# A change to a kernel

A Trainium2 kernel in raw Bass. Each change is traced through the code before it is run; then its result is given, and at the end why.

## The inputs

The reference program's inputs, by name, type and shape:

~~~text
x: float32 [4, 1024, 256]
ctx_1024: float32 [4, 154, 256]
fside_BxSxS2_0: float32 [4, 1024, 154]
L0_attn_cons_vec: float32 [16]
L0_attn_Wq: float32 [256, 256]
L0_attn_bq: float32 [256]
L0_attn_Wk: float32 [256, 256]
L0_attn_bk: float32 [256]
L0_attn_Wv: float32 [256, 256]
L0_attn_bv: float32 [256]
L0_attn_cg_W: float32 [256, 16]
L0_attn_cg_b: float32 [16]
L0_attn_am_W: float32 [16, 16]
L0_attn_am_b: float32 [16]
L0_attn_ca_Win: float32 [256, 768]
L0_attn_ca_bin: float32 [768]
L0_attn_ca_Wout: float32 [256, 256]
L0_attn_ca_bout: float32 [256]
L0_attn_mc_Win: float32 [256, 768]
L0_attn_mc_bin: float32 [768]
L0_attn_mc_Wout: float32 [256, 256]
L0_attn_mc_bout: float32 [256]
L0_attn_Wo: float32 [256, 256]
L0_attn_bo: float32 [256]
L0_xattn_Wq: float32 [256, 256]
L0_xattn_bq: float32 [256]
L0_xattn_Wk: float32 [256, 256]
L0_xattn_bk: float32 [256]
L0_xattn_Wv: float32 [256, 256]
L0_xattn_bv: float32 [256]
L0_xattn_Wo: float32 [256, 256]
L0_xattn_bo: float32 [256]
L0_xattn_distance_scaling: float32 []
L0_ffn_gate_w: float32 [256, 8]
L0_ffn_w_gate: float32 [8, 256, 512]
L0_ffn_w_up: float32 [8, 256, 512]
L0_ffn_w_down: float32 [8, 512, 256]
L0_ffn_ws_gate: float32 [256, 512]
L0_ffn_ws_up: float32 [256, 512]
L0_ffn_ws_down: float32 [512, 256]
~~~

## The kernel

This version passes the check below. Parts that the changes do not touch are left out, as marked.

~~~python
from collections import namedtuple
from contextlib import ExitStack
import concourse.bass as bass
from concourse import mybir
F32 = mybir.dt.float32
FR = mybir.dt.float32r
U32 = mybir.dt.uint32
I32 = mybir.dt.int32
BF = mybir.dt.bfloat16
ALU = mybir.AluOpType
ACT = mybir.ActivationFunctionType
AX = mybir.AxisListType
P = 128
B = 4
S = 1024
H = 256
KH = H // P
TOK = B * S
CH = 512
NT = CH // P
CPB = S // CH
NCH = TOK // CH
# ... lines 23 to 36 left out
NE = 8
# ... lines 38 to 60 left out
def identity_phase(nc, ident):
    with ExitStack() as stack:
        k = Kit(nc, stack, "id")
        ones = k.sem("ones")
# ... lines 65 to 67 left out
        def _(dve):
            dve.memset(ident[:], 1.0).then_inc(ones, 1)
        @block.gpsimd
        def _(pool):
            pool.wait_ge(ones, 1)
# ... lines 73 to 75 left out
def input_projections(nc, A, scr, ident, first, first_in):
    with ExitStack() as stack:
        k = Kit(nc, stack, "in")
        Q0, K0, G0, CQ, CK, V0, CV = (n * H for n in range(7))
        NW = 7 * H
        raw, wa, wb = k.sb("raw", [P, KH, NW]), k.sb("wa", [P, KH, NW], FR), k.sb("wb", [P, KH, NW], FR)
# ... lines 82 to 99 left out
        cg_done, wa_done, w_done, am_done, v_set, cons_set, g_ps, g_done = (
            k.sem(n) for n in ("cg_done", "wa_done", "w_done", "am_done", "v_set", "cons_set", "g_ps", "g_done"))
# ... lines 102 to 124 left out
        def _(sp):
            for src, col in ((A["L0_attn_Wq"], Q0), (A["L0_attn_Wk"], K0), (A["L0_attn_Wv"], V0)):
                sp.dma_start(raw[:, :, col:col + H], src.rearrange("(k p) n -> p k n", p=P)).then_inc(w_in, 16)
            ca = A["L0_attn_ca_Win"].rearrange("(k p) n -> p k n", p=P)
            sp.dma_start(raw[:, :, CQ:CQ + 2 * H], ca[:, :, 0:2 * H]).then_inc(w_in, 16)
            sp.dma_start(raw[:, :, CV:CV + H], ca[:, :, 2 * H:3 * H]).then_inc(w_in, 16)
# ... lines 131 to 166 left out
        def _(pool):
# ... lines 168 to 176 left out
            with pool.Fori(0, B) as b:
                for hf in range(CPB):
                    i = 2 * b + hf
                    for s in range(NS):
                        pool.wait_ge(a_done, NS * i + s + 1)
                        pool.tensor_tensor(ab[:, s % 4, 1], t[:, s % 4], ab[:, s % 4, 0], ALU.subtract).then_inc(b_done, 1)
        @block.tensor
        def _(pe):
# ... lines 185 to 196 left out
            def chunk(i, hf, more):
                pe.wait_ge(xb_done, i + 2)
                la, lb = halves(xa[:, hf]), halves(xb[:, hf])
                for n in range(NB):
# ... lines 201 to 209 left out
                    if kinds[n] == "v":
                        tok = slice((n - NB + NT) * P, (n - NB + NT + 1) * P)
                        mm3(pe, pso[:, n % 2], [x[:, tok] for x in la], [x[:, tok] for x in lb],
                            halves(wa, slice(V0, V0 + 2 * H)), halves(wb, slice(V0, V0 + 2 * H))).then_inc(mm_done, 1)
                    else:
                        w = slice(wcol[n], wcol[n] + P)
                        mm3(pe, pso[:, n % 2], halves(wa, w), halves(wb, w), la, lb).then_inc(mm_done, 1)
            turn(0)
            pe.wait_ge(w_done, 1)
# ... lines 219 to 265 left out
        def _(dve):
# ... lines 267 to 269 left out
            for kh in range(KH):
                dve.tensor_copy(raw[:, kh, G0:G0 + H].rearrange("p (h d) -> p h d", h=NH),
# ... lines 272 to 277 left out
            dve.tensor_copy(wa[:], raw[:]).then_inc(wa_done, 1)
            dve.wait_ge(wa_done, 1)
            dve.tensor_tensor(wb[:], raw[:], wa[:].bitcast(F32), ALU.subtract).then_inc(w_done, 1)
# ... lines 281 to 283 left out
            def take(i, slot):
                dve.wait_ge(xa_done, i + 1)
                dve.tensor_tensor(xb[:, slot], psx[:], xa[:, slot].bitcast(F32), ALU.subtract).then_inc(xb_done, 1)
# ... lines 287 to 324 left out
NTILE = 2 * TOK // SLOTS + NE - 1
# ... lines 326 to 329 left out
BT = 2
SHARED = TOK // (BT * P)
def expert_matrices(A, e):
    if e == NE:
# ... lines 334 to 337 left out
    for dst, name, r, part in ((q, "q", 0, 0), (k, "k", 0, 0), (q, "q", 1, 0), (k, "k", 1, 1)):
# ... lines 339 to 349 left out
def attend_narrow(nc, scr, A, side, first, first_in, pair, pair_in):
    with ExitStack() as stack:
# ... lines 352 to 434 left out
        def _(pool):
# ... lines 436 to 442 left out
            pieces = [(e, m) for e in range(NE + 1) for m in range(3)]
# ... lines 444 to 452 left out
            for n, (e, m) in enumerate(pieces):
# ... lines 454 to 458 left out
                pool.tensor_tensor(pair[:, n % 2, 1], wraw[:, n % 2], pair[:, n % 2, 0].bitcast(F32), ALU.subtract)\
                    .then_inc(lo_done, 1)
                pool.wait_ge(lo_done, n + 1)
                pool.dma_start(scr["ws"][e * P:(e + 1) * P, :, m * PIECE:(m + 1) * PIECE], pair[:, n % 2].bitcast(F32))\
# ... lines 463 to 587 left out
def wide_attentions(nc, A, scr, ident, pair, pair_in, context, context_in):
    with ExitStack() as stack:
# ... lines 590 to 599 left out
        ONES = 32
# ... lines 601 to 613 left out
        ones = k.sb("ones", [P, ONES])
# ... lines 615 to 701 left out
        raw = ab[:].rearrange("p r a n -> p (r a n)")
        def raw_weights(ncols):
            return raw[:, 0:KH * ncols].rearrange("p (k n) -> p k n", k=KH)
# ... lines 705 to 943 left out
        def _(pool):
            def split_weights(done, src, first, kh):
# ... lines 946 to 948 left out
                pool.tensor_tensor(w[:, 1, kh, part], src[:, kh, part], w[:, 0, kh, part].bitcast(F32), ALU.subtract).then_inc(w_lo, 1)
# ... lines 950 to 973 left out
            for x in range(END):
# ... lines 975 to 999 left out
                for kind, what, c, n in at(x - 2):
                    i = number(kind, c)
                    u = buffers(kind, c)
                    if what == "mix":
                        pool.wait_ge(za_done, KH * i + n + 1)
                        pool.tensor_tensor(u.zb[:, n], u.a[:, n], u.za[:, n].bitcast(F32), ALU.subtract).then_inc(zb_done, 1)
# ... lines 1006 to 1009 left out
        def _(pe):
# ... lines 1011 to 1060 left out
            def glue(kind, what, c, n):
# ... lines 1062 to 1067 left out
                if what == "sums":
                    for j in range(HP):
                        pe.wait_ge(sum_done[j], (KC - 1) * (c + 1))
                    for j in range(HP):
                        last = pe.matmul(dst[j * ONES:(j + 1) * ONES], ones[:], sums[:, c % CPB, j], start=True, stop=True)
# ... lines 1073 to 1210 left out
        def _(dve):
# ... lines 1212 to 1231 left out
            def answer(kind, what, c, n):
# ... lines 1233 to 1252 left out
                elif what == "query":
# ... lines 1254 to 1256 left out
                    dve.scalar_tensor_tensor(out=b.ab[:, q % ABR, 1], in0=src, scalar=by, in1=b.ab[:, q % ABR, 0],
                                             op0=ALU.add, op1=ALU.subtract).then_inc(pg_free, 1)
# ... lines 1259 to 1275 left out
                elif what == "turn":
                    dve.wait_ge(xa_done, KH * c + n + 1)
                    xa, xb = turned(c)
                    dve.tensor_tensor(xb[:, n], src, xa[:, n].bitcast(F32), ALU.subtract).then_inc(pg_free, 1)
# ... lines 1280 to 1285 left out
            def reciprocals(i):
# ... lines 1287 to 1293 left out
                dve.tensor_tensor(recip[:, 1], rden[:], recip[:, 0], ALU.subtract).then_inc(recip_lo, 1)
# ... lines 1295 to 1298 left out
            dve.memset(ones[:], 1.0).then_inc(ones_set, 1)
# ... lines 1300 to 1305 left out
            for x in range(END):
# ... lines 1307 to 1316 left out
                for kind, what, c, n in at(x - 2):
                    if what == "wide":
# ... lines 1319 to 1321 left out
                        dve.tensor_tensor(u.cnb[:, n], u.c64[:, n], u.cna[:, n].bitcast(F32), ALU.subtract).then_inc(cnb_done, 1)
# ... lines 1323 to 1331 left out
                if x == NSTEP:
# ... lines 1333 to 1335 left out
                    dve.tensor_tensor(selflo[:, 0:NSELF], flat[:, 0:NSELF], selfhi[:, 0:NSELF], ALU.subtract).then_inc(self_lo, 1)
                if x in prepared:
                    reciprocals(number(*prepared[x]))
def load_context(eng, A, tiles, loaded, n):
    ctx, raw, kbias, vbias, scaling = tiles
    if n == 0:
        eng.dma_start(ctx[:], A["ctx_1024"].rearrange("b (c e) h -> e (b c) h", c=2)).then_inc(loaded[0], 16)
    if n in (1, 2):
        eng.dma_start(raw[:, :, (n - 1) * H:n * H], A["L0_xattn_" + ("Wk", "Wv")[n - 1]].rearrange("(k p) n -> p k n", p=P))\
# ... lines 1345 to 1352 left out
def context_projections(nc, A, scr, ident, dist, distF, distT, tiles, loaded, queries, queries_in, keys, identF):
    with ExitStack() as stack:
# ... lines 1355 to 1357 left out
        ctx, raw, kbias, vbias, scaling = tiles
        ctx_in, w_in, small_in = loaded
        wa, wb = k.sb("wa", [P, KH, 2 * H], FR), k.sb("wb", [P, KH, 2 * H], FR)
# ... lines 1361 to 1367 left out
        names = ("zeroed", "ones_set", "wa_done", "w_done", "s_chain", "ln_done", "scaled", "px_ready", "xa_done",
                 "xb_done", "k_ready", "t_done", "a_done", "b_done", "v_ready", "v_done", "pd_ready", "pd_act", "pd_dve",
                 "stored", "rounded")
        (zeroed, ones_set, wa_done, w_done, s_chain, ln_done, scaled, px_ready, xa_done, xb_done, k_ready, t_done, a_done,
# ... lines 1372 to 1395 left out
        def _(pool):
# ... lines 1397 to 1406 left out
            for s in range(len(k_units)):
                pool.wait_ge(a_done, s + 1)
                pool.tensor_tensor(ab[:, s, 1], t[:, s], ab[:, s, 0], ALU.subtract).then_inc(b_done, 1)
# ... lines 1410 to 1414 left out
        def _(pe):
# ... lines 1416 to 1423 left out
            pe.wait_ge(w_done, 1)
            for n, (j, u) in enumerate(k_units):
# ... lines 1426 to 1428 left out
                mm3(pe, po[:, n % 2, 0:HB * EP].rearrange("p (e n) -> p e n", n=EP), halves(wa, w), halves(wb, w),
                    halves(xa, blocks), halves(xb, blocks)).then_inc(k_ready, 1)
            for n in range(NE_):
# ... lines 1432 to 1436 left out
                mm3(pe, po[0:EP, n % 2, 0:H], halves(xa, n), halves(xb, n), halves(wa, w), halves(wb, w)).then_inc(v_ready, 1)
# ... lines 1438 to 1468 left out
        def _(dve):
            dve.memset(tiny[:], 1e-9).then_inc(s_chain, 1)
            dve.wait_ge(w_in, 32)
            dve.tensor_copy(wa[:], raw[:]).then_inc(wa_done, 1)
            dve.wait_ge(wa_done, 1)
            dve.tensor_tensor(wb[:], raw[:], wa[:].bitcast(F32), ALU.subtract).then_inc(w_done, 1)
            for n, (kh, u) in enumerate(x_units):
                dve.wait_ge(xa_done, n + 1)
                blocks = slice(HB * u, HB * u + HB)
                dve.tensor_tensor(xb[:, kh, blocks, 0:E2], px[:, n % 2, :, 0:E2], xa[:, kh, blocks, 0:E2].bitcast(F32), ALU.subtract)\
# ... lines 1479 to 1506 left out
def attend_cross(nc, scr, ident, distF, distT, queries, queries_in, ks, identF):
    with ExitStack() as stack:
# ... lines 1509 to 1603 left out
        def _(pool):
# ... lines 1605 to 1607 left out
            for b in range(B):
                if b >= 2:
                    pool.wait_ge(biased_ready, NSTEP * NG * (b - 1))
                for e in range(2):
                    pool.tensor_copy(biasa[:, b % 2, e], distT[:, b, e]).then_inc(biasa_done, 1)
                    pool.wait_ge(biasa_done, 2 * b + e + 1)
                    pool.tensor_tensor(biasb[:, b % 2, e], distT[:, b, e], biasa[:, b % 2, e].bitcast(F32), ALU.subtract)\
# ... lines 1615 to 1713 left out
        def _(dve):
# ... lines 1715 to 1731 left out
            def reciprocals(b):
                dve.wait_ge(den_in, 16 * b + 16)
                dve.reciprocal(rden[:], den[:]).then_inc(recip_done, 1)
                dve.wait_ge(recip_done, b + 1)
                if b:
                    dve.wait_ge(recip_out, 32 * b)
                dve.tensor_copy(recip[:, 0].bitcast(FR), rden[:]).then_inc(recip_hi, 1)
                dve.wait_ge(recip_hi, b + 1)
                dve.tensor_tensor(recip[:, 1], rden[:], recip[:, 0], ALU.subtract).then_inc(recip_lo, 1)
            dve.memset(mneg[:], 0.0).then_inc(mneg_set, 1)
            dve.wait_ge(mneg_set, 1)
            for n in range(NM):
                unit(0, n)
            for G in range(NGRP):
                for s in range(NSTEP):
                    qh, e = divmod(s, 2)
                    done = NSTEP * G + s
                    dve.wait_ge(plain_ready, done + 1)
                    if done >= 2:
                        dve.wait_ge(pv_done, done - 1)
                    cols = slice(qh * CH, (qh + 1) * CH)
                    dve.tensor_tensor(probs[:, s % 2, PLAIN], pst[0:EP, PLAIN],
                                      distT[:, G // NG, e, cols].unsqueeze(1).broadcast_to([EP, 2, CH]), ALU.add).then_inc(add_done, 1)
                    if G + 1 < NGRP:
                        for n in range(PER * s, PER * s + PER):
                            unit(G + 1, n)
# ... lines 1758 to 1764 stand in the diff
        k = Kit(nc, stack, "ex")
        TT = TOK // P
        SH2 = SHARED - SH1
        BLOCK = BT * P
        WS = 2 * EW
        NGB = 3
        FIRST = 2 * SH1
        SECOND = FIRST + NTILE
        LAST = NTILE - 1
        ROUNDS = (NTILE - 1) // NX - 1
# ... lines 1775 to 1782 stand in the diff
        wflat = w[:].rearrange("p s a n -> p (s a n)").bitcast(FR)
        gated, hid = k.sb("gated", [P, 2, CH]), k.sb("hid", [P, 2, CH])
        ha, hb = k.sb("ha", [P, 2, CH], FR), k.sb("hb", [P, 2, CH], FR)
        early = k.sb("early", [P, BT * ASIDE, H])
        NST = 4
        PER = 2
        stats, mv = k.sb("stats", [P, NST, BT, 6]), k.sb("mv", [P, NST, BT, 2])
        std, rstd, lean, eps = k.sb("std", [P, NST, BT]), k.sb("rstd", [P, NST, BT]), k.sb("lean", [P, NST, BT]), k.sb("eps", [P, 1])
        other = k.sb("other", [P, TT, 2])
        which, until, rows_of = k.sb("which", [P, NTILE], I32), k.sb("until", [P, NE], I32), k.sb("rows_of", [P, NTILE], U32)
        lt = early[0:NE, ASIDE:ASIDE + 4].rearrange("p (n b) h -> p n (b h)", n=2)
        grid = [P, TT, NE]
        logits = early[:, ASIDE + 4].rearrange("p (t e) -> p t e", e=NE)
        with ExitStack() as passing:
            r = Kit(nc, passing, "ro")
            raw, wa, wb = r.sb("raw", [P, KH, NE]), r.sb("wa", [P, KH, NE], FR), r.sb("wb", [P, KH, NE], FR)
            rank = r.sb("rank", [P, NE])
            MOST = TOK // SLOTS
            step, number, lanes, row, spare = (r.sb("step", [P, MOST]), r.sb("number", [P, NTILE]), r.sb("lanes", [P, P]), r.sb("row", [P, 1]),
                                               r.sb("spare", [P, NTILE + 1]))
            upper, ones = r.sb("upper", [P, P]), r.sb("ones", [P, P])
            upperF, onesF = r.sb("upperF", [P, P], FR), r.sb("onesF", [P, P], FR)
            restart, plain = r.sb("restart", [P, NE, TT]), r.sb("plain", [P, NE])
            with ExitStack() as joining:
                r = Kit(nc, joining, "pc")
                obias = r.sb("obias", [P, H])
# ... lines 1809 to 1817 left out
            place, running, within = (r.sb(n, [P, NE, TT]) for n in ("place", "running", "within"))
            both = r.sb("both", [P, NE, TT], FR)
            steps = r.sb("steps", [P, NE, MOST])
            after = r.sb("after", [P, NTILE, NE])
            blocks, end, shift = r.sb("blocks", [P, NE]), r.sb("end", [P, NE]), r.sb("shift", [P, NE])
# ... lines 1823 to 1845 left out
        py = k.ps("py", [P, BT, CH])
        ring = k.ps("ring", [P, KH, CH])
        psx, psh = ring[:, 0].rearrange("p (k n) -> p k n", k=KH), ring[:, 1].rearrange("p (f n) -> p f n", f=FB)
        pl, pt = ring[0:NE, 0], ring[:, 1, 0:NT * NE].rearrange("p (t e) -> p t e", e=NE)
        counted = psx.rearrange("p k (e t) -> p k e t", e=NE)
        inverse = ring[:, 1, 0:2 * NTILE].rearrange("p (a n) -> p a n", a=2)
        g_in, shared_in, experts_in, w_in, w_ready = k.sem("g_in"), k.sem("shared_in"), k.sem("experts_in"), k.sem("w_in"), k.sem("w_ready")
        wa_done, w_done, rank_set, l_ready, l_done, t_ready, t_done, chain, less_top, exp_done = (k.sem(n) for n in (
            "wa_done", "w_done", "rank_set", "l_ready", "l_done", "t_ready", "t_done", "chain", "less_top", "exp_done"))
        tri_set, tables, plain_set, cast_done, chosen_both, c_ready, shares_done, routed = (k.sem(n) for n in (
            "tri_set", "tables", "plain_set", "cast_done", "chosen_both", "c_ready", "shares_done", "routed"))
# ... lines 1857 to 1865 left out
        y_ready, y_taken, acc_done = k.sem("y_ready"), k.sem("y_taken"), k.sem("acc_done")
# ... lines 1867 to 1871 left out
        recip_done, recip_hi, recip_lo, spread_out, cn_done, cna_done, cnb_done, projected, res_done, nstats_done = (k.sem("n_" + n) for n in (
            "recip_done", "recip_hi", "recip_lo", "spread_out", "cn_done", "cna_done", "cnb_done", "projected", "res_done", "stats_done"))
# ... lines 1874 to 1882 left out
        def unit_of(c):
            return range(c - LEAD, c - LEAD + 1) if LEAD <= c < LEAD + LED else ()
        def joined(c):
            return range(PER * (c - 1), PER * c) if c > 0 else ()
        def group_of(u):
            return range(u - MARK, u - MARK + 1) if MARK <= u < MARK + NGROUP else ()
# ... lines 1889 to 1893 left out
        def _(sp):
            def load(expert, n):
                sp.dma_start(w[:, n], scr["ws"][expert * P:(expert + 1) * P]).then_inc(w_in, 16)
            def load_rows(c):
                heads, tok = chunk(c)
                if c >= 2:
                    sp.wait_ge(cnb_done, KH * (c - 1))
                for n in range(KH):
                    part = slice(heads.start + n * NH // KH, heads.start + (n + 1) * NH // KH)
                    sp.dma_start(c64[:, c % 2, n], craw_v[part, 0:HD, tok]).then_inc(c_in[c % 2], 16)
            def load_residual(c):
                if c >= 3:
                    sp.wait_ge(x_done, NT * (c - 2))
                sp.dma_start(xt[:, c % 3], scr["x1"][c * CH:(c + 1) * CH].rearrange("(t p) h -> p t h", p=P)).then_inc(xt_in[c % 3], 16)
            def load_reciprocals(c):
                heads, tok = chunk(c)
                if c >= 2:
                    sp.wait_ge(spread_out, KH * (c - 1))
                for part in range(2):
                    sp.dma_start(rs[32 * part:32 * part + NH, c % 2].bitcast(F32), scr["rself"][part, heads, tok]).then_inc(rs_in[c % 2], 16)
            last = slice((B - 1) * NH, B * NH)
            load_rows(0)
            sp.wait_ge(rs_zero, 1)
            load_reciprocals(0)
            sp.dma_start(oraw, A["L0_xattn_Wo"].rearrange("(k p) n -> p k n", p=P)).then_inc(o_in, 16)
            sp.dma_start(obias[:], rows(A["L0_xattn_bo"])).then_inc(obias_in, 16)
            load_residual(0)
            load_rows(1)
# ... lines 1922 to 1931 stand in the diff
                    for part in range(2):
                        sp.dma_start(scr["rself"][part, last].rearrange("x (k n) -> x k n", n=P), recip[:, part]).then_inc(recip_out, 16)
                if c + 2 == CPB * (B - 1):
                    sp.wait_ge(recip_out, 32)
                if c + 2 < NCH:
# ... lines 1937 to 1942 stand in the diff
            sp.dma_start(w[:, 1], scr["ws"][0:P]).then_inc(experts_in, 16)
            sp.wait_ge(tagged, 2)
            sp.wait_ge(shares_done, 2)
            sp.dma_start(x_v[0], acc[:]).then_inc(x_out[0], 16)
            sp.wait_ge(relabelled, 2)
            sp.dma_start(x_v[1], acc[:]).then_inc(x_out[1], 16)
            sp.wait_ge(experts_in, 16)
            sp.sem_inc(w_ready, 2)
            sp.wait_ge(routed, 2)
            sp.wait_ge(y_ready, BT * SH1)
            load(1, 0)
            sp.wait_ge(w_in, 16)
            sp.sem_inc(w_ready, 1)
            for e in range(2, NE + 1):
                freed = sp.value_load(until[0:1, e - 2:e - 1], min_val=1, max_val=BT * SH1 + NTILE)
                sp.wait_ge(y_ready, freed)
                load(e, (e + 1) % 2)
                sp.wait_ge(w_in, 16 * e)
                sp.sem_inc(w_ready, 1)
            def fetch(q):
                sp.dma_start(got[:, q % NGB].rearrange("p t c h -> p t (c h)"), y_v[q]).then_inc(got_in[q % NGB], 16)
            sp.wait_ge(all_back, 1)
            for q in range(NGB):
                fetch(q)
            for q in range(NPAIR):
                if q + NGB < NPAIR:
# ... lines 1969 to 1974 left out
        def _(pool):
# ... lines 1976 to 2000 left out
            def lower_rows(c):
                for n in range(KH):
# ... lines 2003 to 2005 left out
                    pool.tensor_tensor(cnb[:, c % 2, n], c64[:, c % 2, n], cna[:, c % 2, n].bitcast(F32), ALU.subtract)\
# ... lines 2007 to 2010 left out
            for e in range(NE):
                pool.memset(rank[:, e:e + 1], float(NE - e)).then_inc(rank_set, 1)
            pool.iota(acc[:, :, H:H + 1].bitcast(I32), [[2, TT], [0, 1]], base=0, channel_multiplier=2 * TT).then_inc(tagged, 1)
            pool.iota(other[:, :, 0:1].bitcast(I32), [[2, TT], [0, 1]], base=1, channel_multiplier=2 * TT).then_inc(tagged, 1)
            pool.memset(ones[:], 1.0).then_inc(tri_set, 1)
            pool.memset(restart[:], 1.0).then_inc(tri_set, 1)
            pool.iota(step[:], [[SLOTS, MOST]], base=0, channel_multiplier=0, allow_small_or_imprecise_dtypes=True)\
                .then_inc(tables, 1)
            pool.iota(number[:], [[1, NTILE]], base=0, channel_multiplier=0, allow_small_or_imprecise_dtypes=True)\
                .then_inc(tables, 1)
            pool.wait_ge(tri_set, 2)
            pool.memset(restart[:, :, 0:1], 0.0).then_inc(tables, 1)
            pool.affine_select(out=upper[:], in_=ones[:], compare_op=ALU.is_gt, fill=0.0, base=0,
                               pattern=[[1, P]], channel_multiplier=-1).then_inc(tables, 1)
            pool.wait_ge(tables, 4)
            pool.memset(step[:, 0:1], -1.0).then_inc(tables, 1)
            pool.iota(lanes[:], [[1, P]], base=0, channel_multiplier=0, allow_small_or_imprecise_dtypes=True).then_inc(tables, 1)
            pool.iota(row[:], [[1, 1]], base=0, channel_multiplier=1, allow_small_or_imprecise_dtypes=True).then_inc(tables, 1)
            pool.iota(spare[:].rearrange("p (n m) -> p n m", m=BLANK), [[0, (NTILE + 1) // BLANK], [P, BLANK]], base=JUNK + 1,
                      channel_multiplier=1, allow_small_or_imprecise_dtypes=True).then_inc(tables, 1)
# ... lines 2031 to 2051 left out
                pool.indirect_dma_start(scr["ys"], bass.IndirectOffsetOnAxis(ap=xrow[:, i % NX, H:H + 1].bitcast(U32), axis=0),
                                        yrow[:, i % 2], None).then_inc(back[i % 2], 16)
                if i:
                    pool.wait_ge(back[(i - 1) % 2], 16 * ((i - 1) // 2 + 1))
                    pool.sem_inc(y_free, 1)
                    if i - 1 + NX < NTILE:
                        fetch(i - 1 + NX)
            pool.wait_ge(back[LAST % 2], 16 * (LAST // 2 + 1))
            pool.sem_inc(all_back, 1)
            for q in range(NPAIR):
                pool.wait_ge(got_in[q % NGB], 16 * (q // NGB + 1))
                pool.tensor_tensor(got[:, q % NGB, :, 0], got[:, q % NGB, :, 0], got[:, q % NGB, :, 1], ALU.add).then_inc(summed, 1)
            for n in range(NX):
                pool.wait_ge(rows_in[n], 16 * len(range(n, NTILE, NX)))
        @block.tensor
        def _(pe):
            def matrix(at, part, first, n, cols):
                return wflat[:, bass.ds(at + part * EW + first + n * cols, cols)]
            def ends(at, part, f):
                lo = at + part * EW + D0 + f * H
                return wflat[:, lo:lo + H]
            def spread(c):
                pe.wait_ge(rs_in[c % 2], 32 * (c // 2 + 1))
                for n in range(KH):
                    if 1 <= c <= 2:
                        pe.wait_ge(cn_done, KH * (c - 1) + n + 1)
                    if c >= 3:
# ... lines 2079 to 2084 stand in the diff
                        pe.wait_ge(res_done, NT * c + tt - BT + 1)
                    tok = slice(tt * P, (tt + 1) * P)
                    la, lb = [cna[:, c % 2, x, tok] for x in range(KH)], [cnb[:, c % 2, x, tok] for x in range(KH)]
                    mm3(pe, py[:, tt % BT, H:2 * H], la, lb, [oa[:, n] for n in range(KH)], [ob[:, n] for n in range(KH)])\
                        .then_inc(projected, 1)
            def turn_rows(c):
                pe.wait_ge(x_done, NT * c + NT)
                for n in range(KH):
                    if c + 2 < NCH:
                        pe.wait_ge(cn_done, KH * (c + 2) + n + 1)
                    else:
                        pe.wait_ge((l_done, t_done)[n], c)
                    for tt in range(NT):
                        last = pe.transpose(ring[:, n, tt * P:(tt + 1) * P], acc[:, NT * c + tt, n * P:(n + 1) * P], ident[:])
                    last.then_inc(turned, 1)
            def logit(c):
                if c == 0:
                    pe.wait_ge(w_done, 1)
                pe.wait_ge(xl_done, KH * c + KH)
                tok = slice(c * CH, (c + 1) * CH)
                mm3(pe, pl, halves(wa), halves(wb), halves(xa, tok), halves(xb, tok)).then_inc(l_ready, 1)
            def logit_turn(c):
                pe.wait_ge(l_done, c + 1)
                pe.wait_ge(xl_done, KH * (c + 1))
                if c >= 1:
                    pe.wait_ge(t_done, c)
                for tt in range(NT):
                    last = pe.transpose(pt[:, tt], lt[:, c % 2, tt * P:(tt + 1) * P], ident[0:NE, 0:NE])
                last.then_inc(t_ready, 1)
            def shared_hidden(c, p, u, at):
                tok = bass.ds(c * BLOCK, BLOCK)
                for dst, first_, free, ready in ((pg, G0, gated_done, g_ready), (pu, U0, hid_done, u_ready)):
                    pe.wait_ge(free, u + 1)
                    for f in range(2):
                        lo = at + first_ + (2 * p + f) * P
                        la, lb = ([wflat[:, lo + part * EW + n * D:lo + part * EW + n * D + P] for n in range(KH)] for part in range(2))
                        last = mm3(pe, dst[:, u % 2, f * BLOCK:(f + 1) * BLOCK], la, lb, halves(xa, tok), halves(xb, tok))
                    last.then_inc(ready, 1)
            def shared_down(c, p, u, at):
                if p == 0:
                    pe.wait_ge(acc_done, BT * c + BT)
# ... lines 2126 to 2135 left out
            def count():
                pe.wait_ge(cast_done, 2)
                pe.wait_ge(chosen_both, 1)
                pe.wait_ge(t_done, NCH)
                pe.matmul(counted[:, 0], upperF[:], both[:], start=True, stop=True)
                pe.matmul(counted[:, 1], onesF[:], both[:], start=True, stop=True).then_inc(c_ready, 1)
# ... lines 2142 to 2161 left out
                return pe.snap(((e + 1) % 2) * WS)
            def expert_of(i):
                return pe.value_load(which[0:1, bass.ds(i, 1)], min_val=0, max_val=NE - 1)
            def hidden(i, par, e, at):
                pe.wait_ge(w_ready, e + 2)
                pe.wait_ge(xb_done, i + 1)
                for dst, first_, free, ready in ((pg, G0, gated_done, g_ready), (pu, U0, hid_done, u_ready)):
                    pe.wait_ge(free, FIRST + i + 1)
                    last = mm3(pe, dst[:, par], [xsa[:, par, n] for n in range(KH)], [xsb[:, par, n] for n in range(KH)],
                               [matrix(at, 0, first_, n, D) for n in range(KH)], [matrix(at, 1, first_, n, D) for n in range(KH)])
                    last.then_inc(ready, 1)
            def down(i, par, at):
                pe.wait_ge(b_done, FIRST + i + 1)
                pe.wait_ge(y_taken, i + 1)
                for f in range(FB):
                    da, db = (matrix(at, part, D0, f, H) for part in range(2))
                    for n, (x, y) in enumerate(((ha, da), (ha, db), (hb, da))):
                        last = pe.matmul(py[:, par, 0:H], x[:, par, f * P:(f + 1) * P], y, start=(f == 0 and n == 0),
                                         stop=(f == FB - 1 and n == 2))
                last.then_inc(y_ready, 1)
            def hidden_unit(u):
                c, p = divmod(u, 2)
                shared_hidden(c, p, u, 0)
            def down_unit(u):
                c, p = divmod(u, 2)
                shared_down(c, p, u, 0)
            pe.wait_ge(sel_done, 2)
# ... lines 2189 to 2210 stand in the diff
                hidden_unit(u)
                down_unit(u - 1)
                for g in group_of(u - 1):
                    invert(g)
            down_unit(FIRST - 1)
            pe.wait_ge(routed, 2)
            turn(0, 0, 0)
            turn(1, 1, 0)
            pe.wait_ge(acc_done, BT * SH1 + BT)
            e = expert_of(0)
            at = offset(e)
            hidden(0, 0, e, at)
            turn(2, 2, 0)
            turn_hidden(0, 0)
            def tiles(base, r, count):
                e = expert_of(base + 1)
                ats = [None, offset(e)]
                for n in range(1, count + 1):
                    hidden(base + n, n % 2, e, ats[1])
                    if n == 1:
                        ats[0] = offset(expert_of(base))
                    if n < count:
                        e = expert_of(base + n + 1)
                        ats.append(offset(e))
                    down(base + n - 1, (n - 1) % 2, ats.pop(0))
                    if not (isinstance(base, int) and base + n + 2 >= NTILE):
# ... lines 2237 to 2242 left out
            pe.wait_ge(w_ready, NE + 2)
            for c in range(SH2):
                u = SECOND + 2 * c
                shared_hidden(SH1 + c, 0, u, WS)
                if c == 0:
                    down(LAST, LAST % 2, at)
                else:
                    shared_down(SH1 + c - 1, 1, u - 1, WS)
                shared_hidden(SH1 + c, 1, u + 1, WS)
                if c == 0:
                    pe.wait_ge(y_taken, NTILE + 2)
                shared_down(SH1 + c, 0, u, WS)
            shared_down(SHARED - 1, 1, SECOND + 2 * SH2 - 1, WS)
        @block.scalar
        def _(act):
            def gate(u, buf):
                act.wait_ge(g_ready, u + 1)
                act.wait_ge(hid_done, u + 1)
                act.activation(gated[:, buf], pg[:, buf], ACT.Silu).then_inc(gated_done, 1)
# ... lines 2262 to 2284 left out
                act.wait_ge(lean_done, BT * q + BT)
                for n in range(BT):
                    tile_ = acc[:, BT * q + n, 0:H]
                    act.activation(tile_, tile_, ACT.Identity, bias=lean[:, q % NST, n:n + 1], scale=rstd[:, q % NST, n:n + 1])\
                        .then_inc(norm_done, 1)
            act.sem_inc(y_taken, 2)
            act.sem_inc(y_free, 2)
            def copy_logits(c):
                act.wait_ge(l_ready, c + 1)
                if c >= 2:
                    act.wait_ge(t_ready, c - 1)
                act.activation(lt[:, c % 2], pl, ACT.Copy).then_inc(l_done, 1)
            def upper_rows(c):
                for n in range(KH):
                    act.wait_ge(cn_done, KH * c + n + 1)
                    if c >= 2:
                        act.wait_ge(projected, NT * (c - 1))
                    act.activation(cna[:, c % 2, n], c64[:, c % 2, n], ACT.Copy).then_inc(cna_done, 1)
            def normalise_rows(c):
                act.wait_ge(slopes_done, c + 1)
                for tt in range(NT):
                    act.activation(acc[:, NT * c + tt, 0:H], xt[:, c % 3, tt], ACT.Identity, bias=shift_by[:, c % 2, tt:tt + 1],
                                   scale=slope[:, c % 2, tt:tt + 1]).then_inc(x_done, 1)
            def take_rows(c):
                for n in range(KH):
                    act.wait_ge(turned, KH * c + n + 1)
                    act.activation(xa[:, n, c * CH:(c + 1) * CH], ring[:, n], ACT.Copy).then_inc(xu_done, 1)
# ... lines 2312 to 2325 stand in the diff
            act.activation(prob[:], prob[:], ACT.Exp).then_inc(exp_done, 1)
            act.wait_ge(eps_set, 1)
            act.wait_ge(tables, 8)
            for u in range(LED, FIRST):
                gate(u, u % 2)
                for g in group_of(u):
                    name(g)
            take(0, 0)
            take(1, 1)
            gate(FIRST, 0)
            take(2, 0)
            upper_half(0, 0)
            def tiles(base, count):
                for n in range(1, count + 1):
                    gate(FIRST + base + n, n % 2)
                    keep(base + n - 1, (n - 1) % 2, n - 1)
                    if not (isinstance(base, int) and base + n + 2 >= NTILE):
                        take(base + n + 2, n % 2)
                    upper_half(base + n, n % 2)
            with act.Fori(0, ROUNDS) as r:
                tiles(NX * r, NX)
            tiles(NX * ROUNDS, NX)
            for c in range(SH2):
                u = SECOND + 2 * c
                gate(u, u % 2)
                for q in joined(c - 1):
                    deviations(q)
                gate(u + 1, (u + 1) % 2)
# ... lines 2354 to 2364 left out
        def _(dve):
# ... lines 2366 to 2378 left out
            def scores():
                dve.wait_ge(t_done, NCH)
                link(dve.tensor_reduce(top[:], logits, AX.X, ALU.max))
                dve.tensor_tensor(prob[:], logits, over(top), ALU.subtract).then_inc(less_top, 1)
# ... lines 2383 to 2386 left out
            def first_choice():
                dve.wait_ge(rank_set, NE)
# ... lines 2389 to 2400 left out
            def starts():
# ... lines 2402 to 2406 left out
                link(dve.tensor_tensor(steps[:], grown.broadcast_to([P, NE, MOST]), step[:].unsqueeze(1).broadcast_to([P, NE, MOST]),
                                       ALU.is_gt))
                link(dve.tensor_reduce(blocks[:], steps[:], AX.X, ALU.add))
                link(dve.tensor_tensor_scan(end[:], plain[:], blocks[:], 0.0, ALU.mult, ALU.add))
                link(dve.tensor_tensor(shift[:], end[:], blocks[:], ALU.subtract))
                link(dve.tensor_scalar(shift[:], shift[:], float(SLOTS), None, ALU.mult))
            def places():
                link(dve.tensor_tensor(place[:], running[:], within[:], ALU.subtract))
                link(dve.tensor_tensor(place[:], place[:], shift[:].unsqueeze(2).broadcast_to([P, NE, TT]), ALU.add))
# ... lines 2416 to 2425 left out
            def experts_of_tiles():
                link(dve.tensor_tensor(after[:], number[:].unsqueeze(2).broadcast_to([P, NTILE, NE]),
                                       end[:].unsqueeze(1).broadcast_to([P, NTILE, NE]), ALU.is_ge))
                link(dve.tensor_reduce(expert[:], after[:], AX.X, ALU.add))
                dve.tensor_scalar(which[:], expert[:], float(NE - 1), None, ALU.min).then_inc(routed, 1)
                dve.tensor_scalar(until[:], end[:], float(BT * SH1), None, ALU.add).then_inc(routed, 1)
# ... lines 2432 to 2451 left out
            def shared_hidden(u, buf):
                product(u, buf)
                dve.wait_ge(hid_done, u + 3)
                dve.tensor_copy(ha[:, buf], hid[:, buf]).then_inc(a_done, 1)
                dve.wait_ge(a_done, u + 1)
                dve.tensor_tensor(hb[:, buf], hid[:, buf], ha[:, buf].bitcast(F32), ALU.subtract).then_inc(b_done, 1)
            def lower_half(u, par):
                dve.wait_ge(a_done, u + 1)
                dve.tensor_tensor(hb[:, par], ring[:, 1], ha[:, par].bitcast(F32), ALU.subtract)\
                    .then_inc(b_done, 1)
            def take(i, par):
                dve.wait_ge(xa_done, i + 1)
                dve.tensor_tensor(xsb[:, par], psx[:, :, 0:SLOTS], xsa[:, par].bitcast(F32), ALU.subtract).then_inc(xb_done, 1)
            def accumulate(first_, c, into):
                for n in range(BT):
                    dve.wait_ge(y_ready, first_ + n + 1)
                    dve.tensor_tensor(into[:, BT * c + n, 0:H], acc[:, BT * c + n, 0:H], py[:, n, 0:H], ALU.add).then_inc(acc_done, 1)
            def combine(q):
                pair = acc[:, BT * q:BT * q + BT, 0:H]
                dve.wait_ge(acc_done, BT * q + 2 * BT)
# ... lines 2472 to 2490 left out
            dve.sem_inc(acc_done, BT)
            dve.memset(eps[:], EPS).then_inc(eps_set, 1)
            def reciprocals():
# ... lines 2494 to 2498 left out
                dve.tensor_tensor(recip[:, 1], rden, recip[:, 0], ALU.subtract).then_inc(recip_lo, 1)
# ... lines 2500 to 2502 left out
                    dve.wait_ge(spread_out, KH * c + n + 1)
                    dve.tensor_tensor(c64[:, c % 2, n], c64[:, c % 2, n], ring[:, n], ALU.mult).then_inc(cn_done, 1)
            def add(c, tt):
                if tt == 0:
                    dve.wait_ge(biased, c + 1)
                dve.wait_ge(projected, NT * c + tt + 1)
                dve.tensor_tensor(xt[:, c % 3, tt], xt[:, c % 3, tt], py[:, tt % BT, H:2 * H], ALU.add).then_inc(res_done, 1)
                dve.wait_ge(res_done, NT * c + tt + 1)
                if c >= 2:
                    dve.wait_ge(nmv_done, NT * (c - 2) + tt + 1)
                dve.bn_stats(nstats[:, c % 2, tt], xt[:, c % 3, tt]).then_inc(nstats_done, 1)
            def spreads(c):
                dve.wait_ge(nstats_done, NT * c + NT)
                if c >= 2:
                    dve.wait_ge(slopes_done, c - 1)
                for tt in range(NT):
                    dve.bn_aggr(nmv[:, c % 2, tt], nstats[:, c % 2, tt]).then_inc(nmv_done, 1)
            def take_logits(c):
                dve.wait_ge(t_ready, c + 1)
                dve.tensor_copy(logits[:, c * NT:(c + 1) * NT], pt).then_inc(t_done, 1)
            def take_rows(c):
                for n in range(KH):
                    dve.wait_ge(xu_done, KH * c + n + 1)
                    tok = slice(c * CH, (c + 1) * CH)
                    dve.tensor_tensor(xb[:, n, tok], ring[:, n], xa[:, n, tok].bitcast(F32), ALU.subtract).then_inc(xl_done, 1)
            def join_block(c):
# ... lines 2529 to 2534 stand in the diff
            dve.wait_ge(sel_set, 1)
            dve.tensor_copy(sel[0:32], self32[:]).then_inc(sel_done, 1)
            dve.tensor_copy(sel[32:64], self32[:]).then_inc(sel_done, 1)
            multiply(0)
            dve.wait_ge(o_in, 16)
# ... lines 2540 to 2558 stand in the diff
                    multiply(c + 1)
                if c < NCH:
# ... lines 2561 to 2573 stand in the diff
                if u and u % 2 == 0:
                    join_block(u // 2 - 1)
                if u == PICK1:
# ... lines 2577 to 2585 stand in the diff
                if u == SPLIT:
                    tiles_and_lanes()
                for g in group_of(u):
                    mark(g)
                if u == INDEX:
                    index()
                if u == OWNER:
                    experts_of_tiles()
            accumulate(BT * (SH1 - 1), SH1 - 1, acc)
            take(0, 0)
            take(1, 1)
            product(FIRST, 0)
            take(2, 0)
            lower_half(FIRST, 0)
            def tiles(base, count):
                for n in range(1, count + 1):
                    product(FIRST + base + n, n % 2)
                    if not (isinstance(base, int) and base + n + 2 >= NTILE):
                        take(base + n + 2, n % 2)
                    lower_half(FIRST + base + n, n % 2)
            with dve.Fori(0, ROUNDS) as r:
                tiles(NX * r, NX)
            tiles(NX * ROUNDS, NX)
            for c in range(SH2):
                u = SECOND + 2 * c
                shared_hidden(u, u % 2)
                if c:
                    accumulate(BT * SH1 + NTILE + BT * (c - 1), SH1 + c - 1, acc)
                shared_hidden(u + 1, (u + 1) % 2)
# ... lines 2615 to 2618 left out
            accumulate(BT * SH1 + NTILE + BT * (SH2 - 1), SHARED - 1, acc)
# ... lines 2620 to 2628 left out
def decoder_layer(nc, A, out):
    scr = {name: nc.dram_tensor("scr_" + name, shape, F32, kind="Internal").ap() for name, shape in dict(
# ... lines 2631 to 2634 left out
        xm=[CPB, GH * CH], xcraw=[B * NH * AH, S], ws=[(NE + 1) * P, 2, EW], xs=[XROWS, ROW], ys=[JUNK + BLANK * P, H]).items()}
    def named(**names):
        return {key: scr[name] for key, name in names.items()}
    with ExitStack() as stack:
# ... lines 2639 to 2644 left out
        with ExitStack() as inner:
            k = Kit(nc, inner, "context")
            context = (k.sb("rows", [E2, 2 * B, H]), k.sb("raw", [P, KH, 2 * H]), k.sb("kbias", [P, KH]), k.sb("vbias", [P, H]),
# ... lines 2648 to 2661 left out
            with ExitStack() as early:
                dist = Kit(nc, early, "raw").sb("dist", [P, B, S // P, S2])
# ... lines 2664 to 2696 left out
~~~

## The check

Each version is built for the chip and then run in the instruction-level simulator with its race detector on. The run must end, and the outputs must be finite and agree with the reference within bounds. A version can fail by a data race, a semaphore race, a deadlock, NaN or inf, wrong values, a read of memory that it has not written, or a refusal by the build. The simulator fills memory that was never written with NaN and refuses most reads of bytes that still belong to an earlier tile.

## Change 1, to the kernel above

~~~diff
--- before.py
+++ after.py
@@ -1758,7 +1758,7 @@
                 if G >= NG and G % NG == 1:
                     reciprocals(G // NG - 1)
 ASIDE = SHARED // 2
-SH1 = 5 * SHARED // 8
+SH1 = 11 * SHARED // 16
 NX = 10
 def run_experts(nc, A, scr, ident, xa, xb, acc, w, out):
     with ExitStack() as stack:
@@ -1775,8 +1775,8 @@
         NPAIR = TT // BT
         GN = 8
         NGROUP = 2 * TT // GN
-        LEAD, LED = 6, 3
-        PICK1, PICK2, SHARE, START, PLACE, SPLIT, MARK = range(LED, LED + 7)
+        LEAD, LED = 2, 7
+        PICK1, PICK2, START, PLACE, SPLIT, MARK = range(LED, LED + 6)
         INDEX = MARK + NGROUP
         OWNER = INDEX + 1
         MAGIC = 12582912.0
@@ -1922,10 +1922,9 @@
             load_reciprocals(1)
             load_residual(1)
             sp.dma_start(den, craw_v[last, HD].rearrange("x (k n) -> x k n", n=P)).then_inc(den_in, 16)
-            sp.dma_start(raw[:], A["L0_ffn_gate_w"].rearrange("(k p) n -> p k n", p=P)).then_inc(g_in, 16)
             sp.wait_ge(ob_done, 1)
             load_residual(2)
-            sp.dma_start(w[:, 0], scr["ws"][NE * P:(NE + 1) * P]).then_inc(shared_in, 16)
+            sp.dma_start(raw[:], A["L0_ffn_gate_w"].rearrange("(k p) n -> p k n", p=P)).then_inc(g_in, 16)
             for c in range(NCH):
                 if c == 1:
                     sp.wait_ge(recip_lo, 1)
@@ -1937,6 +1936,9 @@
                     load_reciprocals(c + 2)
                 if c + 2 < NCH:
                     load_rows(c + 2)
+                if c == 1:
+                    for part in range(2):
+                        sp.dma_start(w[:, 0, part], scr["ws"][NE * P:(NE + 1) * P, part]).then_inc(shared_in, 16)
                 if c + 3 < NCH:
                     load_residual(c + 3)
             sp.wait_ge(projected, NT * NCH)
@@ -2079,6 +2081,8 @@
                         pe.wait_ge((l_done, t_done)[n], c - 2)
                     pe.matmul(ring[:, n], sel[:, n], rs[:, c % 2], start=True, stop=True).then_inc(spread_out, 1)
             def project(c):
+                if c > LEAD + 1:
+                    pe.wait_ge(acc_done, BT * ((c - LEAD) // 2) + BT)
                 pe.wait_ge(cnb_done, KH * c + KH)
                 for tt in range(NT):
                     if NT * c + tt >= BT:
@@ -2189,22 +2193,23 @@
             spread(0)
             pe.wait_ge(ob_done, 1)
             for c in range(NCH + 2):
+                if c < NCH:
+                    project(c)
                 if c >= 2:
                     logit(c - 2)
-                if c < NCH:
-                    project(c)
+                for u in unit_of(c):
+                    pe.wait_ge(shared_in, 32)
+                    hidden_unit(u)
                 if c >= 2:
                     logit_turn(c - 2)
                 if c + 1 < NCH:
                     spread(c + 1)
                 for u in unit_of(c):
-                    pe.wait_ge(shared_in, 16)
-                    hidden_unit(u)
+                    if u % 2:
+                        down_unit(u - 1)
+                        down_unit(u)
                 if 1 <= c <= NCH:
                     turn_rows(c - 1)
-                for u in unit_of(c):
-                    if u:
-                        down_unit(u - 1)
             for u in range(LED, FIRST):
                 if u == START:
                     count()
@@ -2312,14 +2317,14 @@
             act.sem_inc(gated_done, 2)
             upper_rows(0)
             for c in range(NCH + 2):
+                if 1 <= c <= NCH:
+                    normalise_rows(c - 1)
                 if c >= 2:
                     copy_logits(c - 2)
-                if 1 <= c <= NCH:
-                    normalise_rows(c - 1)
+                for u in unit_of(c):
+                    gate(u, u % 2)
                 if c + 1 < NCH:
                     upper_rows(c + 1)
-                for u in unit_of(c):
-                    gate(u, u % 2)
                 if 1 <= c <= NCH:
                     take_rows(c - 1)
             act.wait_ge(less_top, 1)
@@ -2529,6 +2534,16 @@
                 if c == ASIDE:
                     dve.wait_ge(x_out[1], 16)
                 accumulate(BT * c, c, early if c < ASIDE else acc)
+            def tables_of_router():
+                dve.wait_ge(g_in, 16)
+                dve.tensor_copy(wa[:], raw[:]).then_inc(wa_done, 1)
+                dve.memset(plain[:], 1.0).then_inc(plain_set, 1)
+                dve.wait_ge(wa_done, 1)
+                dve.tensor_tensor(wb[:], raw[:], wa[:].bitcast(F32), ALU.subtract).then_inc(w_done, 1)
+                dve.wait_ge(plain_set, 1)
+                dve.wait_ge(tables, 8)
+                dve.tensor_copy(upperF[:], upper[:]).then_inc(cast_done, 1)
+                dve.tensor_copy(onesF[:], ones[:]).then_inc(cast_done, 1)
             dve.memset(rs.bitcast(F32), 0.0).then_inc(rs_zero, 1)
             dve.memset(sel[:].bitcast(F32), 0.0).then_inc(sel_set, 1)
             dve.wait_ge(sel_made, 5)
@@ -2540,19 +2555,12 @@
             dve.tensor_copy(oa, oraw).then_inc(oa_done, 1)
             dve.wait_ge(oa_done, 1)
             dve.tensor_tensor(ob, oraw, oa.bitcast(F32), ALU.subtract).then_inc(ob_done, 1)
-            dve.wait_ge(g_in, 16)
-            dve.tensor_copy(wa[:], raw[:]).then_inc(wa_done, 1)
-            dve.memset(plain[:], 1.0).then_inc(plain_set, 1)
-            dve.wait_ge(wa_done, 1)
-            dve.tensor_tensor(wb[:], raw[:], wa[:].bitcast(F32), ALU.subtract).then_inc(w_done, 1)
-            dve.wait_ge(plain_set, 1)
-            dve.wait_ge(tables, 8)
-            dve.tensor_copy(upperF[:], upper[:]).then_inc(cast_done, 1)
-            dve.tensor_copy(onesF[:], ones[:]).then_inc(cast_done, 1)
             for c in range(NCH + 2):
                 if c < NCH:
                     for tt in range(NT):
                         add(c, tt)
+                for u in unit_of(c):
+                    shared_hidden(u, u % 2)
                 if c >= 2:
                     take_logits(c - 2)
                 if c + 1 < NCH:
@@ -2561,13 +2569,12 @@
                     spreads(c)
                 if c == 0:
                     reciprocals()
+                    tables_of_router()
                 for u in unit_of(c):
-                    shared_hidden(u, u % 2)
+                    if u % 2:
+                        join_block(u // 2)
                 if 1 <= c <= NCH:
                     take_rows(c - 1)
-                for u in unit_of(c):
-                    if u and u % 2 == 0:
-                        join_block(u // 2 - 1)
             scores()
             for u in range(LED, FIRST):
                 shared_hidden(u, u % 2)
@@ -2577,9 +2584,8 @@
                     first_choice()
                 if u == PICK2:
                     second_choice()
-                if u == SHARE:
+                if u == START:
                     shares()
-                if u == START:
                     starts()
                 if u == PLACE:
                     places()
~~~

### Trace

1. Hunks in order.
- `SH1` becomes 11·8//16; it feeds FIRST, SH2, SECOND, `y_ready`, `acc_done`.
- `LEAD, LED = 2, 7`; SHARE is removed; the router steps are renumbered.
- SP: the `raw` load (`g_in`) moves after `ob_done`; the `w[:, 0]` load leaves.
- SP: two DMAs into `w[:, 0, part]` at c == 1, `shared_in` to 32.
- PE `project`: new wait on `acc_done`.
- PE loop: project, logit, hidden_unit, logit_turn, spread, paired down_units, turn_rows.
- ACT loop: normalise_rows, copy_logits, gate, upper_rows, take_rows.
- DVE: `tables_of_router` is issued at c == 0.
- DVE loop: `shared_hidden` before `take_logits`; `join_block(u // 2)` for odd u.
- DVE: `shares()` and `starts()` both at START.

2. Constants. SHARED = 4096/256 = 16, not 8 as step 1 wrote, so ASIDE = 8, old SH1 = 10, new SH1 = 176//16 = 11, FIRST = 22, SH2 = 5. NGROUP = 2·32/8 = 8. PICK1 = 7, PICK2 = 8, START = 9, PLACE = 10, SPLIT = 11, MARK = 12, INDEX = 20, OWNER = 21 = FIRST − 1, inside the loop; the old values were OWNER = 18, FIRST = 20. `unit_of(c)` gives u = c − 2 for c = 2..8, u = 0..6. PE's `invert` groups use `group_of(u - 1)`, u − 1 up to 20, so groups at 12..19 are all covered.

3. Inputs of `hidden_unit(u)`. It reads `xa`, `xb` at block u//2, in chunk u//4. `shared_hidden` has no wait on `xl_done`. `logit(c - 2)` precedes it and waits `xl_done >= KH*(c-2) + KH`, which covers chunk u ≥ u//4. DVE's `take_rows` follows `xu_done`, so `xa` is covered too. `shared_in >= 32` is the full count of both DMAs.

4. Is the new place of the `w[:, 0]` load safe? It follows `sp.wait_ge(ob_done, 1)` in SP order as before. At c == 1 SP first waits `recip_lo` (DVE c = 0) and `cnb_done >= 4` for `load_rows(3)`, needing `multiply(1)`, which DVE issues in c = 0. Neither depends on PE's `shared_in` wait at c = 2. `g_in` comes after `ob_done`, and `tables_of_router` waits later on DVE: no cycle. The `wa` split uses the same engine and operands.

5. Down units. PE issues down 0, 1 at c = 3, down 2, 3 at c = 5, down 4, 5 at c = 7; the tail loop starts with `hidden_unit(7)`, `down_unit(6)`. DVE issues `join_block` 0, 1, 2 at c = 3, 5, 7; the tail gives `join_block(3)` at u = 8. The sequence is complete. `acc_done` starts at 2 and gains 2 per block: 4, 6, 8. `shared_down` with p = 0 waits 2, 4, 6 for blocks 0, 1, 2: block 0's is met by the starting 2, the others already by the previous join. The body of `shared_down` (lines 2126 to 2135) is left out.

6. The banks of `py`. `py[:, n]` is one bank: `project` writes `H:2*H`, `accumulate` reads `0:H`. The Trainium skill, PSUM — Partial Sum Buffer, states that two engines in one bank and quadrant collide even at disjoint columns, and that a `first_mm` clears the bits of the whole bank.
- project after a join: c = 4 waits `acc_done >= 2·1+2 = 4` (block 0); c = 5 waits 4; c = 6 waits 6 (block 1); c = 7 waits 6. Each matches the last join.
- down after `add`: down at c = 3 writes `py` while DVE's `add(3, tt)` reads it. `down_unit(1)` needs `b_done` from DVE `shared_hidden(1)`, issued after `add(3)`, but `down_unit(0)` needs only the c = 2 one. PE has issued `logit_turn(1)` and `spread(4)` before it. `spread(4)` waits `(l_done, t_done)[n] >= 2`, and `t_done` 2 comes from `take_logits(1)`, issued on DVE at c = 3 after `add(3)`, which itself waited `res_done >= NT*c+tt+1`. At c = 5 and c = 7: `spread(6)` waits `t_done >= 4` from c = 5, after `add(5)`. At c = 7 no `spread` is issued, since c + 1 = NCH. What orders `down_unit(4)` at c = 7 against `add(7, tt)`?

7. PE at c = 7: project(7), logit(5), hidden_unit(5), logit_turn(5), down_unit(4). `project(7)` waits `res_done >= 28+tt−1` for tt = 0..3, at most 30, which covers `add(7,0)` and `add(7,1)` only. `add(7,2)` reads bank 0 and `add(7,3)` bank 1.
- `logit(5)` waits `xl_done >= 12`, from `take_rows(5)` at DVE c = 6.
- `hidden_unit(5)` waits `gated_done >= 6` and `hid_done >= 6`. `gated_done` starts at 2, so 6 is gate(3), ACT c = 5. DVE's `hid_done >= u + 3` after `product(u)` shows the same offset, so 6 is product(3), DVE c = 5.
- `logit_turn(5)` waits `l_done >= 6`, `xl_done >= 12`, `t_done >= 5`. `t_done` 5 is `take_logits(4)`, DVE c = 6. `l_done` 6 is `copy_logits(5)` on ACT at c = 7, after `normalise_rows(6)`, which waits `slopes_done >= 7`, derived from chunk 6's statistics, so DVE c = 6 work.
- `down_unit(4)` waits `acc_done >= 6` (c = 5 join) and, by the pattern of `down`, `b_done >= 5` from `shared_hidden(4)`, DVE c = 6.
None of these follows `add(7,2)` or `add(7,3)`. The `down_unit(4)` matmuls write `py[:, n, 0:H]`, as `accumulate` reads them, in the banks those adds read. In the old order `turn_rows(c - 1)` and units at c = 6..8 preceded the down; at c = 7 no down was issued for u = 1 except `down_unit(0)` after `turn_rows(6)`, with `logit` before `project`. There `turn_rows(6)` waited `x_done >= 28`, `l_done >= 6`, `t_done >= 6`; `t_done` 6 is `take_logits(5)`, DVE c = 7, after `add(7)`. That wait now comes after the downs. The ordering is lost: PE's write and DVE's read in one bank are unordered.

8. Does timing hide it? Between project(7) and down(4), PE runs logit, hidden (24 matmuls) and transposes, so DVE very likely finishes its adds first in time. The columns are disjoint, so values stay right; only the missing order on the bank remains for the detector.

9. The `ring` banks. `logit(c-2)` writes `ring[0:NE, 0]` after `xl_done` covers `take_rows(c-2)`, the last reader of `turn_rows(c-2)`. `spread(c)` data in `ring` was consumed by `multiply(c)`, ordered through `cnb_done` in `project(c)`; `turn_rows` waits `cn_done` as before. At c = 8, 9 the `l_done`/`t_done` waits hold. This closes.

10. Cycles. DVE c = 3: `shared_hidden(1)` needs gate(1), which needs `hidden_unit(1)`, issued before `logit_turn(1)` on PE. ACT issues `copy_logits` before `gate`, and `gate` before `upper_rows`. `join_block(0)` needs the downs, which need `spread(4)`, which needs `take_logits(1)`, earlier on DVE. `accumulate` reads `acc` blocks 0..2, written by `normalise_rows` of chunks 0, 1, ordered through `xu_done`. `hidden_unit(1)` rewrites neither `ha` slot; `shared_hidden(2)` rewrites `ha[:, 0]` after `join_block(0)` on DVE. Every wait is met by an earlier-issued producer.

11. Router. `count()` at START waits `chosen_both` from u = 8; `shares()` then `starts()` keep their order. `early` tiles 0..5 are written while `lt` uses 8..11 and `logits` 12: disjoint.

12. Weighing. No build, deadlock or value fault shows in the printed lines. The one fault is step 7: `down_unit(4)` at c = 7 writes the `py` banks with no order after `add(7,2)` and `add(7,3)`. The missing order holds on every schedule, though `shared_down`'s hidden waits and the disjoint columns leave room for a pass. The forecast is a data race on PSUM.

Verdict before the run: it fails with a data race (chance of passing: 42 in 100).

### Result

The version failed with a data race.

~~~text
PsumBankConflict: PSUM bank conflict (core 0): PE WRITE(ex_py) and the earlier DVE READ(ex_py) both use PSUM bank 4, partitions 0-31, and nothing orders them: the earlier instruction is DVE instruction #2504 and engine PE is only synchronized with DVE instructions through #2502.
Prior Instruction I-34905 : DVE TensorTensor wait:S[ex_n_projected]>=31 out=[dt.float32@pc_xt_set+1536:[[3072, 128], [1, 256]]] in=[dt.float32@pc_xt_set+1536:[[3072, 128], [1, 256]], dt.float32@ex_py_set+256:[[1024, 128], [1, 256]]] op=AluOpType.add  update:S[ex_n_res_done]++1
Current Instruction I-29407 :  PE Matmult wait:S[ex_b_done]>=5 out=[dt.float32@ex_py_set:[[1024, 128], [1, 256]]] in=[dt.float32r@ew_w_set+2048:[[12288, 128], [1, 256]], dt.float32r@ex_ha_set:[[1024, 128], [1, 128]]] start_tensor_calc=True stop_tensor_calc=False tile_size=(128, 128) tile_position=(0, 0) 
~~~

## Trying a fix

Step 7 found this: `projected` >= 31 is 4·7+2+1, so the DVE read is `add(7, 2)` on `py[:, 0]`; `b_done` >= 5 marks PE's `down_unit(4)`. `project(7)` had waited only for `res_done` 30. Each pair of downs needs its chunk's full count.

~~~diff
--- before.py
+++ after.py
@@ -2207,4 +2207,5 @@
                 for u in unit_of(c):
                     if u % 2:
+                        pe.wait_ge(res_done, NT * c + NT)
                         down_unit(u - 1)
                         down_unit(u)
~~~

At c = 3, 5, 7 the wait asks for 16, 24, 32, so every add of the chunk has read both `py` banks before the downs write. DVE issues these adds before `shared_hidden` and `join_block`, and `project(c)` stands earlier on PE, so no cycle arises. `down_unit(6)` waits for the join at c = 7, which follows the adds. The remaining risk is a later fault in the renumbered router or with `SH1` = 11. Chance of passing: 83 in 100.

The patched version passed the check.

The run confirms the cure: with `res_done` at 32, no conflict on `py` is left, nor did another fault show; the patched version was not run on a chip. Each pair of downs needs its chunk's adds to be done, but not each needs the new wait: at c = 3 and 5, `spread(c + 1)` already gave that order through `t_done`. Only c = 7 lacked it. The patch gives up just the overlap of `down_unit(4)` with the last adds.

## Why change 1 failed

The rule, in the message and in the Trainium skill, PSUM — Partial Sum Buffer: two engines in one bank and quadrant need an order, even at disjoint columns. In the passing kernel, `turn_rows(6)` with its wait for `t_done >= 6` preceded `down_unit(0)` at c = 7; the change moved the downs ahead of it. By that page an overlap on a chip raises `PSUM_COLLISION` and corrupts reads; whether these two overlap in time is not run.

The trace in hindsight. Step 7 decided it and named the pair; its counts and the lost `t_done >= 6` hold. Step 1's "11·8//16" is false: `SH1` is 11·16//16 = 11, corrected in step 2. Step 8's "The columns are disjoint, so values stay right" is false: by the PSUM page a colliding read returns wrong data at disjoint columns too. Step 12's "disjoint columns leave room for a pass" is false: the message judges by bank and partitions. Its doubt over the unprinted waits of `shared_down` is settled: none covers `add(7, 2)`. Steps 5 and 7 rested in part on left-out lines (`shared_down`, `product`, the producer of `slopes_done`); step 8's "24 matmuls" rested on the unprinted `mm3`, and its timing on a guess.

To carry over. When matmuls into a shared PSUM bank are moved earlier, find for each loop trip the wait that orders them after the other engine's last access, read or write, to the same bank and quadrant. Check the trip where a guarded call such as `if c + 1 < NCH` drops out and takes its wait along.
